# A change to a kernel

A Trainium2 kernel in Tile for eight cores. Each change is traced through the code before it is run; then its result is given, and at the end why.

## The inputs

From the reference program:

~~~python
kernel_name = 'mk_seq_preln_d2_jaxref_r4_a160ed'
~~~

The reference program's inputs, by name, type and shape, before any split over the cores:

~~~text
L0_attn_x: bfloat16 [2, 2048, 256]
L0_attn_Wqkv: bfloat16 [768, 256]
L0_attn_Wproj: bfloat16 [256, 256]
L0_attn_bproj: bfloat16 [256]
L0_ffn_gate_w: bfloat16 [8, 256]
L0_ffn_w1: bfloat16 [8, 256, 256]
L0_ffn_w3: bfloat16 [8, 256, 256]
L0_ffn_w2: bfloat16 [8, 256, 256]
L1_attn_Wq: bfloat16 [256, 256]
L1_attn_Wk: bfloat16 [256, 256]
L1_attn_Wv: bfloat16 [256, 256]
L1_attn_Wo: bfloat16 [256, 256]
L1_ffn_centroid: bfloat16 [8, 256]
L1_ffn_Wg: bfloat16 [8, 256, 684]
L1_ffn_bg: bfloat16 [8, 684]
L1_ffn_W1: bfloat16 [8, 256, 684]
L1_ffn_b1: bfloat16 [8, 684]
L1_ffn_W2: bfloat16 [8, 684, 256]
L1_ffn_b2: bfloat16 [8, 256]
~~~

## The kernel

This version passes the check below. Parts that the changes do not touch are left out, as marked.

~~~python
import math
import ml_dtypes
import numpy as np
from concourse import mybir
BF = mybir.dt.bfloat16
F32 = mybir.dt.float32
U32 = mybir.dt.uint32
AF = mybir.ActivationFunctionType
OP = mybir.AluOpType
AX = mybir.AxisListType
ALL = [list(range(8))]
CORES = ("core_a", "core_b", "hbm")
def input_shard_spec():
    return {
        "L0_attn_x": (None, CORES, None),
        "L0_ffn_w1": (CORES, None, None),
        "L0_ffn_w3": (CORES, None, None),
        "L0_ffn_w2": (CORES, None, None),
        "L1_attn_Wq": (CORES, None),
        "L1_attn_Wk": (CORES, None),
        "L1_attn_Wv": (CORES, None),
        "L1_attn_Wo": (CORES, None),
    }
def _consts():
    r = np.arange(128)
    ident = np.eye(128)
    same = (r[:, None] // 16) == (r[None, :] // 16)
# ... lines 28 to 34 left out
    iota = np.tile(np.arange(8.0)[None, :], (128, 1))
# ... lines 36 to 40 left out
def kernel(tc, ins, outs):
    nc = tc.nc
    V, S, G, T, Y = nc.vector, nc.scalar, nc.gpsimd, nc.tensor, nc.sync
# ... lines 44 to 48 left out
    with ExitStack() as es:
        cp = es.enter_context(tc.sbuf_pool(name="const", bufs=1))
# ... lines 51 to 55 left out
        ET = mybir.EngineType
        es.enter_context(tc.manual_schedule(engines={ET.PE, ET.Activation, ET.DVE, ET.Pool}))
        rot = [0]
        def pm(shape, dt, name):
            rot[0] = (rot[0] + 1) % 3
            return px(shape, dt, name) if rot[0] == 2 else pg(shape, dt, name)
        def pg(shape, dt, name):
            return pp.tile(shape, dt, name=name, tag="gu", bufs=2)
        def px(shape, dt, name):
            return pp.tile(shape, dt, name=name, tag="x", bufs=1)
        def psc(shape, dt, name):
            return pp.tile(shape, dt, name=name, tag="sc", bufs=2)
        xin = l0.tile([128, 4, 256], BF, name="xin")
        Y.dma_start(out=xin[:], in_=ins["L0_attn_x"].rearrange("b (i p) d -> p (b i) d", p=128))
        cb = cp.tile([128, 264], BF, name="cb")
        S.dma_start(out=cb[:], in_=cb_d[:, :])
        rows = l0.tile([1, 256], BF, name="rows")
        S.dma_start(out=rows[:], in_=ins["L0_attn_bproj"][:].rearrange("(o d) -> o d", o=1))
        wl = l0.tile([128, 3, 2, 256], BF, name="wl")
        wqkv = l0.tile([128, 6, 256], BF, name="wqkv", tag="wqkv")
        cf = cp.tile([128, cf_np.shape[1]], F32, name="cf")
        S.dma_start(out=cf[:], in_=cf_d[:, :])
        Y.dma_start(out=wl[:, 0], in_=ins["L0_ffn_w1"].rearrange("e (c p) d -> p (e c) d", p=128))
        S.dma_start(out=wqkv[:], in_=ins["L0_attn_Wqkv"].rearrange("(c p) d -> p c d", p=128))
        Y.dma_start(out=wl[:, 1], in_=ins["L0_ffn_w3"].rearrange("e (c p) d -> p (e c) d", p=128))
        Y.dma_start(out=wl[:, 2], in_=ins["L0_ffn_w2"].rearrange("e (c p) d -> p (e c) d", p=128))
        wa = l0.tile([128, 256], BF, name="wa")
        for m, nm in enumerate(("Wq", "Wk", "Wv", "Wo")):
            Y.dma_start(out=wa[32 * m:32 * m + 32, :], in_=ins["L1_attn_" + nm][:, :])
        wpr = l0.tile([128, 2, 256], BF, name="wpr")
        Y.dma_start(out=wpr[:], in_=ins["L0_attn_Wproj"].rearrange("(c p) d -> p c d", p=128))
        gc = cp.tile([16, 256], BF, name="gc")
        Y.dma_start(out=gc[0:8, :], in_=ins["L0_ffn_gate_w"][:, :])
        Y.dma_start(out=gc[8:16, :], in_=ins["L1_ffn_centroid"][:, :])
        brow = cp.tile([40, 768], BF, name="brow")
        V.memset(brow[:], 0.0)
        Y.dma_start(out=brow[0:8, 0:684], in_=ins["L1_ffn_bg"][:, :])
        Y.dma_start(out=brow[32:40, 0:684], in_=ins["L1_ffn_b1"][:, :])
        b2r = cp.tile([8, 256], BF, name="b2r")
        Y.dma_start(out=b2r[:], in_=ins["L1_ffn_b2"][:, :])
        ident = cb[:, 0:128]
        bsum = cb[:, 128:256]
        hsum = cb[:, 256:264]
# ... lines 99 to 105 left out
        onesb = cp.tile([1, 128], BF, name="onesb")
        V.memset(onesb[:], 1.0)
        vext = l0.tile([128, 4, 2, 129], BF, name="vext")
        V.memset(vext[:, :, :, 128:129], 1.0)
        vmes, kmes, kall, vall = [], [], [], []
        for b in range(2):
            vmes.append(cp.tile([128, 2, 16, 17], BF, name=f"vme{b}"))
            kmes.append(cp.tile([128, 2, 256], BF, name=f"kme{b}"))
            kall.append(cp.tile([128, 8, 512], BF, name=f"ka{b}"))
            vall.append(cp.tile([128, 8, 544], BF, name=f"va{b}"))
            V.memset(vmes[b][:, :, :, 16:17], 1.0)
        wg = cp.tile([128, 2, 8 * 684 + 84], BF, name="wg")
        wu = cp.tile([128, 2, 8 * 684 + 84], BF, name="wu")
        def load_gu():
            for c in range(2):
                for w, nm in ((wg, "L1_ffn_Wg"), (wu, "L1_ffn_W1")):
                    for h in range(2):
                        Y.dma_start(out=w[:, c, h * 2736:(h + 1) * 2736].rearrange("p (e h) -> p e h", e=4),
                                    in_=ins[nm][4 * h:4 * h + 4, c * 128:(c + 1) * 128, :].rearrange("e p h -> p e h"))
        x1 = cp.tile([128, 4, 256], F32, name="x1")
        x2 = cp.tile([128, 4, 256], F32, name="x2")
        neglead, lead1 = cf[:, 181:182], cf[:, 182:183]
        EPS = 1e-6
        def ln(src, n, tag):
            st = sp.tile([128, n, 6], F32, name="st", tag="st" + tag)
            mv = sp.tile([128, n, 2], F32, name="mv", tag="mv" + tag)
            for t in range(n):
                V.bn_stats(st[:, t], src(t))
            for t in range(n):
                V.bn_aggr(mv[:, t], st[:, t])
            rs = sp.tile([128, n], F32, name="rs", tag="rs" + tag)
            ve = sp.tile([128, n], F32, name="ve", tag="ve" + tag)
            V.tensor_scalar(ve[:], mv[:, :, 1], 1e-5, None, op0=OP.add)
            G.tensor_tensor(rs[:], ve[:], eneg[:, :n], op=OP.pow)
            return mv, rs
        def pw(src, expo, n, tag):
            o = sp.tile([128, n], F32, name="pw", tag="pw" + tag)
            G.tensor_tensor(o[:], src, expo[:, :n], op=OP.pow)
            return o
        def top2(lg, tag):
            m8 = sp.tile([128, 8], F32, name="m8", tag="m8" + tag)
            i8 = sp.tile([128, 8], U32, name="i8", tag="i8" + tag)
            f8 = sp.tile([128, 2], F32, name="f8", tag="f8" + tag)
            V.max(m8[:], lg)
            V.max_index(i8[:], m8[:], lg)
            V.tensor_copy(f8[:], i8[:, 0:2])
            return m8, f8
        def weights(dst, f8, th, half):
            w01 = sp.tile([128, 2], F32, name="w01", tag="w01")
            V.tensor_scalar(w01[:, 0:1], th[:], 0.5 * half, 0.5 * half, op0=OP.mult, op1=OP.add)
            V.tensor_scalar(w01[:, 1:2], th[:], -0.5 * half, 0.5 * half, op0=OP.mult, op1=OP.add)
            t1 = sp.tile([128, 8], F32, name="t1", tag="t1")
            t2 = sp.tile([128, 8], F32, name="t2", tag="t2")
            V.tensor_scalar(t1[:], iota8, f8[:, 0:1], w01[:, 0:1], op0=OP.is_equal, op1=OP.mult)
            V.tensor_scalar(t2[:], iota8, f8[:, 1:2], w01[:, 1:2], op0=OP.is_equal, op1=OP.mult)
            V.tensor_add(dst, t1[:], t2[:])
        def bcast(dst, src):
            with tc.collective(replica_groups=ALL, shared_outs=[dst[:]], sems=1) as cc:
                (r0,) = cc.sems
                n = cc.remote_dma_broadcast_einops(dst[:], src, remote_sem=r0, repeat="R p f -> S p R f")
                cc.wait_inc(r0, n, acquire=[dst[:]])
        wqkvT = l0.tile([128, 2, 768], BF, name="wqkvT")
        xnT = l0.tile([128, 2, 512], BF, name="xnT")
        wmA = l0.tile([128, 1024], BF, name="wmA")
        wmB = l0.tile([128, 768], BF, name="wmB")
        wallA = cp.tile([128, 8, 1024], BF, name="wallA", tag="wallA")
        wallB = cp.tile([128, 8, 768], BF, name="wallB", tag="wallB")
# ... lines 173 to 180 left out
        xn = l0.tile([128, 4, 256], BF, name="xn")
# ... lines 182 to 197 left out
        phk = l0.tile([128, 4, 256], BF, name="phk")
        kvs = l0.tile([128, 4, 17], F32, name="kvs")
        kva = l0.tile([128, 8, 68], F32, name="kva")
# ... lines 201 to 208 left out
        for b in range(2):
            kvp = kvps[b]
            ek = l0.tile([128, 2, 256], BF, name="ek", bufs=2)
# ... lines 212 to 215 left out
        qT = l0.tile([128, 2, 512], BF, name="qT")
        qp = psc([128, 2, 512], F32, "qp")
        kps = []
        for b in range(2):
# ... lines 220 to 224 left out
            km = l0.tile([128, 2, 8, 16], BF, name="km", bufs=2)
# ... lines 226 to 234 left out
        bbs = l0.tile([128, 256], BF, name="bbs")
# ... lines 236 to 238 left out
        eq = l0.tile([128, 2, 512], BF, name="eq", tag="wqkv")
# ... lines 240 to 252 left out
        wprT = l0.tile([128, 2, 256], BF, name="wprT")
# ... lines 254 to 258 left out
        gcT = cp.tile([128, 2, 16], BF, name="gcT")
# ... lines 260 to 263 left out
        kvr = l0.tile([128, 4, 17], F32, name="kvr")
        V.tensor_reduce(kvr[:].rearrange("p a b -> p (a b)"), kva[:].rearrange("p r f -> p f r"), axis=AX.X, op=OP.add)
        kvbd = l0.tile([128, 4, 8, 17], BF, name="kvbd")
# ... lines 267 to 269 left out
        def out0(b):
# ... lines 271 to 277 left out
            den = sp.tile([128, 2, 16], F32, name="den")
            V.tensor_scalar(den[:], o17[:, :, :, 16], 1e-6, None, op0=OP.add)
            V.reciprocal(den[:], den[:])
            oa = l0.tile([128, 2, 16, 16], BF, name="oa", bufs=2)
# ... lines 282 to 288 left out
            oT = l0.tile([128, 2, 2, 128], BF, name="oT", bufs=2)
# ... lines 290 to 297 left out
        we0 = cp.tile([128, 4, 8], F32, name="we0")
        x2Ts = {}
        def moe0_head(b):
# ... lines 301 to 303 left out
            for i in range(2):
                xm = wp.tile([128, 256], BF, name="xm", bufs=2)
# ... lines 306 to 308 left out
            x2T = wp.tile([128, 2, 256], BF, name="x2T", bufs=2)
# ... lines 310 to 316 left out
        def moe0_route(b):
# ... lines 318 to 324 left out
            m8 = sp.tile([128, 2, 8], F32, name="rm8")
            i8 = sp.tile([128, 2, 8], U32, name="ri8")
            f8 = sp.tile([128, 2, 2], F32, name="rf8")
            dif = sp.tile([128, 2], F32, name="rdif")
# ... lines 329 to 335 left out
            th = sp.tile([128, 2], F32, name="rth")
            S.activation(th[:], dif[:], AF.Tanh, scale=0.5)
            yield
            w = sp.tile([128, 2, 2], F32, name="rw")
            V.tensor_scalar(w[:, 0], th[:], 0.5 * half, 0.5 * half, op0=OP.mult, op1=OP.add)
            V.tensor_scalar(w[:, 1], th[:], -0.5 * half, 0.5 * half, op0=OP.mult, op1=OP.add)
            tk = sp.tile([128, 2, 2, 8], F32, name="rtk")
# ... lines 343 to 347 left out
        def moe0_gu(b, e):
            x2T = x2Ts[b]
            gu = psc([128, 2, 2, 256], F32, "gu")
            for k in range(2):
                for f in range(2):
                    for c in range(2):
                        T.matmul(gu[:, k, f], wallA[:, e, k * 512 + c * 256 + f * 128:k * 512 + c * 256 + f * 128 + 128], x2T[:, c], start=(c == 0), stop=(c == 1))
            sg = l0.tile([128, 2, 256], BF, name="sg", bufs=2)
            S.activation(sg[:], gu[:, 0], AF.Silu)
            hh = wp.tile([128, 2, 256], BF, name="hh", bufs=2)
            V.tensor_mul(hh[:], sg[:], gu[:, 1])
            return hh
        def moe0_dn(b, e, hh, alloc):
# ... lines 361 to 364 left out
            if alloc is pm and (b == 1 or e < 6):
                ys = l0.tile([128, 2, 256], BF, name="ys", bufs=2)
# ... lines 367 to 373 left out
        EARLY = 3
        def moe0_late(b):
            x2T = x2Ts[b]
            prev = None
            for e in range(EARLY, 8):
                gu = []
                for k in range(2):
# ... lines 381 to 385 left out
                    if k == 0:
                        th = wp.tile([128, 2, 256], BF, name="th0", bufs=2)
                        S.activation(th[:], gp[:], AF.Tanh, scale=0.5)
                        yield
                ga = wp.tile([128, 2, 256], BF, name="ga0", bufs=2)
                V.scalar_tensor_tensor(ga[:], th[:], 1.0, gu[0][:], op0=OP.add, op1=OP.mult)
                hh = wp.tile([128, 2, 256], BF, name="hh", bufs=2)
# ... lines 393 to 400 left out
        waT = cp.tile([128, 2, 4, 256], BF, name="waT")
        qpad = cp.tile([128, 2, 2, 4, 256], BF, name="qpad")
        qss = []
        qwait = [False]
        def prep(b):
            st = sp.tile([128, 2, 6], F32, name="pst")
            mv = sp.tile([128, 2, 2], F32, name="pmv")
# ... lines 408 to 411 left out
            rs = sp.tile([128, 2], F32, name="prs")
# ... lines 413 to 416 left out
            spt = wp.tile([128, 2, 256], F32, name="spt", bufs=1)
            ss = sp.tile([128, 2], F32, name="ss")
            sqj = wp.tile([128, 256], BF, name="sqj", bufs=1)
# ... lines 420 to 427 left out
            rt3 = sp.tile([128, 3, 2], F32, name="rt3")
# ... lines 429 to 435 left out
            z = sp.tile([128, 2], F32, name="z")
            w_ = sp.tile([128, 2], F32, name="w_")
            V.tensor_scalar(z[:], rt3[:, 0], 1.0 + EPS, None, op0=OP.max)
            V.tensor_add(w_[:], z[:], rt3[:, 1])
            lnw = sp.tile([128, 2], F32, name="lnw")
            d0 = sp.tile([128, 2], F32, name="d0")
            dn = sp.tile([128, 2], F32, name="dn")
# ... lines 443 to 449 left out
            fv = sp.tile([128, 2], F32, name="fv")
            V.scalar_tensor_tensor(fv[:], lnw[:], 0.001, dn[:], op0=OP.max, op1=OP.mult)
            vb = wp.tile([128, 2, 256], BF, name="vb")
# ... lines 453 to 456 left out
            vT = wp.tile([128, 2, 256], BF, name="vT")
# ... lines 458 to 463 left out
            def projmm(which):
                pr = pm([128, 2, 256], F32, "pr")
                for g in range(2):
                    for c in range(2):
                        T.matmul(pr[:, g], waT[:, c, which, g * 128:(g + 1) * 128], vT[:, c], start=(c == 0), stop=(c == 1))
                return pr
            def proj(which, pr=None):
                cl = wp.tile([128, 2, 256], BF, name="cl", bufs=2)
                pr = pr or projmm(which)
                V.tensor_scalar(cl[:], pr[:], lo5, hi5, op0=OP.max, op1=OP.min)
                sq = wp.tile([128, 2, 256], BF, name="sq", bufs=2)
                V.tensor_mul(sq[:], cl[:], cl[:])
                return cl, sq
            def lead(sq, alloc=pm):
                sm = alloc([128, 2, 256], F32, "sm")
                T.matmul(sm[:].rearrange("p g t -> p (g t)"), bsum, sq[:].rearrange("p g t -> p (g t)"), start=True, stop=True)
                x0 = wp.tile([128, 2, 256], BF, name="x0", bufs=2)
                S.activation(x0[:], sm[:], AF.Sqrt, bias=xb1)
                return x0
            def vproj():
                vp = pm([128, 2, 256], F32, "vp")
                for i in range(2):
                    for c in range(2):
                        T.matmul(vp[:, i], vT[:, c, i * 128:(i + 1) * 128], waT[:, c, 2], start=(c == 0), stop=(c == 1))
                return vp
            def kfin(x0):
                V.scalar_tensor_tensor(kmes[b][:], x0[:], neglead, clk[:], op0=OP.mult, op1=OP.add)
                bcast(kall[b], kmes[b][:].rearrange("p a b -> p (a b)"))
            def vfin(vp, cpy):
                cpy(vmes[b][:, :, :, 0:16], vp[:].rearrange("p i (h m) -> p i h m", h=16))
                bcast(vall[b], vmes[b][:].rearrange("p a b c -> p (a b c)"))
            qs = wp.tile([128, 2, 256], BF, name="qs", bufs=2)
# ... lines 496 to 512 left out
            xe = wp.tile([128, 2, 2, 8, 16], BF, name="xe", bufs=1)
            V.memset(xe[:], 0.0)
            def roots(sq, sign):
# ... lines 516 to 520 left out
                sr = sp.tile([128, 32], F32, name="sr")
# ... lines 522 to 547 left out
            bcast(kall[b], kmes[b][:].rearrange("p a b -> p (a b)"))
            qwait[0] = True
            yield
            qwait[0] = False
            yield from roots(sqq, 1.0)
            V.tensor_add(qs[:], roots_out[1][:], clq[:])
            yield
            for p_ in range(4):
                V.tensor_scalar(qpad[:, b, :, p_], qs[:], par[p_], None, op0=OP.mult)
            yield
        def drain(it):
            for _ in it:
                pass
        def chain(*its):
            for it in its:
                yield from it
        bcol = cp.tile([128, 2, 8, 6], BF, name="bcol")
        bcolf = cp.tile([128, 2, 8, 6], F32, name="bcolf")
        b1x2 = cp.tile([128, 48], F32, name="b1x2")
        csqb = cp.tile([128, 8], F32, name="csqb")
        def late_consts():
            tpb = pm([128, 6, 40], BF, "tpb")
            for c in range(6):
                T.transpose(tpb[:, c], brow[:, c * 128:(c + 1) * 128], ident[0:40, 0:40])
            yield
            for k in range(2):
                V.tensor_copy(bcol[:, k], tpb[:, :, 32 * k:32 * k + 8].rearrange("p c e -> p e c"))
            V.tensor_copy(bcolf[:], bcol[:])
            V.tensor_scalar(b1x2[:], bcolf[:, 1].rearrange("p e c -> p (e c)"), 2.0, None, op0=OP.mult)
            csq = sp.tile([16, 1], F32, name="csq")
            cj = wp.tile([16, 256], BF, name="cj")
            V.scalar_tensor_tensor(cj[:], gc[:], 1.0, gc[:], op0=OP.mult, op1=OP.mult, accum_out=csq[:])
            cdg = sp.tile([16, 16], F32, name="cdg")
            V.tensor_scalar(cdg[:], id16, csq[:], None, op0=OP.mult)
            yield
            cq_p = pm([128, 16], F32, "cq_p")
            T.matmul(cq_p[:], onesf[0:16, :], cdg[:], start=True, stop=True)
            yield
            V.tensor_copy(csqb[:], cq_p[:, 8:16])
            yield
        def idle(n):
            for _ in range(n):
                yield
        def wat_copies():
            wat = wallB[:, :, 512:768].rearrange("p r (c m e) -> p c m r e", c=2, m=4)
            for c in range(2):
                for m in range(4):
                    G.tensor_copy(waT[:, c, m].rearrange("p (r e) -> p r e", r=8), wat[:, c, m])
                yield
# ... lines 597 to 601 left out
        r0 = moe0_route(0)
# ... lines 603 to 612 left out
        moe0_dn(0, 7, hp, pm)
        drain(side)
        p0 = prep(0)
        h_ = []
        for k, _ in enumerate(p0):
            if k < EARLY:
                h_.append(moe0_gu(1, k))
            if 1 <= k <= EARLY:
                moe0_dn(1, k - 1, h_[k - 1], pm)
        e0.close()
        wqs = ExitStack()
        wq = wqs.enter_context(tc.sbuf_pool(name="work1", bufs=2, reuse_waits="tile"))
        wds = []
        def load_wd():
            for h in range(2):
                wd = cp.tile([128, 4, 6, 256], BF, name=f"wd{h}", tag=("wallB", "wallA")[h])
                wds.append(wd)
                V.memset(wd[:, :, 5], 0.0)
                for e in range(4):
                    Y.dma_start(out=wd[:, e, 0:5], in_=ins["L1_ffn_W2"][4 * h + e, 0:640].rearrange("(c p) d -> p c d", p=128))
                Y.dma_start(out=wd[0:44, :, 5], in_=ins["L1_ffn_W2"][4 * h:4 * h + 4, 640:684].rearrange("e p d -> p e d"))
            yield
        def gate_gu():
            V.memset(wg[:, :, 5472:5556], 0.0)
            V.memset(wu[:, :, 5472:5556], 0.0)
            for w in (wg, wu):
                for c in range(2):
                    for h in range(2):
                        V.tensor_copy(w[0:1, c, h * 2736:h * 2736 + 1], vall[0][0:1, 0, 0:1])
            load_gu()
        cond = []
        def flag():
            mx = sp.tile([128, 2, 2], F32, name="mx")
            for b in range(2):
                V.tensor_reduce(mx[:, 0, b:b + 1], kmes[b][:].rearrange("p a b -> p (a b)"), axis=AX.X, op=OP.min)
                yield from idle(4)
                V.tensor_reduce(mx[:, 1, b:b + 1], qss[b][:].rearrange("p a b -> p (a b)"), axis=AX.X, op=OP.max)
                yield from idle(4)
            m2 = sp.tile([128, 2], F32, name="m2")
            V.tensor_reduce(m2[:, 0:1], mx[:, 0], axis=AX.X, op=OP.min)
            V.tensor_reduce(m2[:, 1:2], mx[:, 1], axis=AX.X, op=OP.max)
            fl = cp.tile([128, 8, 2], F32, name="fl")
# ... lines 655 to 657 left out
            fm = sp.tile([128, 2], BF, name="fm")
# ... lines 659 to 664 left out
            f2_ = sp.tile([1, 2], F32, name="f2_")
# ... lines 666 to 669 left out
            bad = cp.tile([1, 1], mybir.dt.int32, name="bad")
# ... lines 671 to 677 left out
        def emit_scores(s):
            blk, g, r, c = steps[s]
            b, i = blk // 2, blk % 2
            kk = kall[b][:].rearrange("p r (g t) -> p r g t", g=2)
            sc = psc([128, 2, 4, 128], F32, "scr")
            for j in range(2):
                T.matmul(sc[:, j], kk[64 * j:64 * j + 64, r, g, c * 128:(c + 1) * 128],
                         qpad[64 * j:64 * j + 64, b, g, :, i * 128:(i + 1) * 128], start=True, stop=True)
            scs[s] = sc
        def emit_exp(s):
            pt = wq.tile([128, 2, 4, 128], BF, name="pt", bufs=3 + 2)
            S.activation(pt[:].rearrange("p a b c -> p (a b c)"), scs.pop(s)[:].rearrange("p a b c -> p (a b c)"), AF.Exp, scale=0.25)
            pts[s] = pt
        def emit_av(s):
            blk, g, r, c = steps[s]
            first = s % 32 == 0
            last = s % 32 == 31
            if first:
                avs[blk] = pp.tile([128, 16, 17], F32, name="av", tag="av", bufs=1)
            av = avs[blk]
            vv = vall[blk // 2][:].rearrange("p r (c h m) -> p r c h m", c=2, h=16)
            pt = pts.pop(s)
            for j in range(2):
                for p_ in range(4):
                    h = 8 * g + 4 * j + p_
                    T.matmul(av[:, h], pt[:, j, p_], vv[:, r, c, h], start=first, stop=(r == 7 and c == 1), skip_group_check=True)
                    first = False
            if last:
                rec = sp.tile([128, 16], F32, name="rec")
                V.reciprocal(rec[:], av[:, :, 16])
                o_sb = wq.tile([128, 16, 16], BF, name="o_sb")
                V.tensor_mul(o_sb[:], av[:, :, 0:16], rec[:].unsqueeze(2).to_broadcast([128, 16, 16]))
                osb[blk] = o_sb
        info = {}
        def pro(t, half, gap=1):
            o_sb = osb[t]
            of = o_sb[:].rearrange("p h m -> p (h m)")
            tp = px([128, 2, 128], BF, "tpo2")
            for c in range(2):
                T.transpose(tp[:, c], of[:, c * 128:(c + 1) * 128], ident)
            oT = wq.tile([128, 2, 128], BF, name="oT2", bufs=1)
            V.tensor_copy(oT[:], tp[:])
            yield
            o2 = px([128, 256], F32, "o2")
            for c in range(2):
                T.matmul(o2[:], oT[:, c], waT[:, c, 3], start=(c == 0), stop=(c == 1))
            o2s = wq.tile([128, 256], F32, name="o2s", bufs=1)
            V.tensor_copy(o2s[:], o2[:])
            junk = wq.tile([128, 256], F32, name="junk", bufs=1)
            n2 = sp.tile([128, 1], F32, name="n2")
# ... lines 728 to 733 left out
            ex = sp.tile([128, 1], F32, name="ex")
            G.tensor_tensor(ex[:], ee[:, 0:1], vn[:], op=OP.pow)
            ri = sp.tile([128, 2], F32, name="ri")
# ... lines 737 to 740 left out
            sh = sp.tile([128, 1], F32, name="sh")
# ... lines 742 to 744 left out
            s2 = sp.tile([128, 1], F32, name="s2")
# ... lines 746 to 753 left out
            yield
            yield from idle(gap)
            xm = wq.tile([128, 256], BF, name="xm2", bufs=1)
            V.tensor_scalar(xm[:], x2[:, t], mv[:, 0, 0:1], rs[:, 0:1], op0=OP.subtract, op1=OP.mult)
            yield
            tp = px([128, 2, 128], BF, "tpm2")
            for c in range(2):
                T.transpose(tp[:, c], xm[:, c * 128:(c + 1) * 128], ident)
            x3T = wq.tile([128, 2, 128], BF, name="x3T")
            V.tensor_copy(x3T[:], tp[:])
            xf = wq.tile([128, 256], F32, name="xf2", bufs=1)
            V.tensor_scalar(xf[:], x2[:, t], mv[:, 0, 0:1], rs[:, 0:1], op0=OP.subtract, op1=OP.mult)
            xsq = sp.tile([128, 1], F32, name="xsq")
            V.scalar_tensor_tensor(junk[:], xf[:], 1.0, xf[:], op0=OP.mult, op1=OP.mult, accum_out=xsq[:])
            we = sp.tile([128, 8], F32, name="we1")
            info[t] = (x3T, we)
            yield
            lp = px([128, 8], F32, "lp2")
            for c in range(2):
                T.matmul(lp[:], x3T[:, c], gcT[:, c, 8:16], start=(c == 0), stop=(c == 1))
            d2 = sp.tile([128, 8], F32, name="d2")
            V.scalar_tensor_tensor(d2[:], lp[:], -2.0, csqb[:], op0=OP.mult, op1=OP.add)
            V.tensor_scalar(d2[:], d2[:], xsq[:], 1e-12, op0=OP.add, op1=OP.max)
            m8, f8 = top2(d2[:], "d")
            ds = pw(m8[:, 0:2], epos, 2, "ds")
            yield
            yield
            dif = sp.tile([128, 1], F32, name="dif2")
            V.tensor_sub(dif[:], ds[:, 0:1], ds[:, 1:2])
            yield
            th = sp.tile([128, 1], F32, name="th")
            S.activation(th[:], dif[:], AF.Tanh, scale=0.5)
            yield
            weights(we[:], f8, th, half)
            web = sp.tile([128, 8], BF, name="web")
            V.tensor_scalar(web[:], we[:], 1.0 / half, None, op0=OP.mult)
            yield
            wtp = px([8, 128], BF, "wtp")
            T.transpose(wtp[:], web[:], ident)
            weT = sp.tile([8, 128], BF, name="weT")
            V.tensor_copy(weT[:], wtp[:])
            yield
            bp = px([128, 256], F32, "bp")
            T.matmul(bp[:], weT[:], b2r[:], start=True, stop=True)
            V.tensor_add(x2[:, t], bp[:], x2[:, t])
            yield
        def gmm(dst, w, q, x3T):
            for k in range(4):
                e, kc = divmod(4 * q + k, 6)
                c0 = e * 684 + kc * 128
                for c in range(2):
                    T.matmul(dst[:, k], w[:, c, c0:c0 + 128], x3T[:, c], start=(c == 0), stop=(c == 1))
        def pav(shape, dt, name):
            return pp.tile(shape, dt, name=name, tag="av", bufs=1)
        def down(t, e, st, alloc=px):
            we = info[t][1]
            dp = alloc([128, 256], F32, "dp1")
            for kc in range(6):
                q, k = divmod(6 * e + kc, 4)
                T.matmul(dp[:], st[q][:, k], wds[e // 4][:, e % 4, kc], start=(kc == 0), stop=(kc == 5))
            if e == 7:
                yms[t] = wq.tile([128, 256], BF, name="ym")
            V.scalar_tensor_tensor(yms[t][:] if e == 7 else x2[:, t], dp[:], we[:, e:e + 1], x2[:, t], op0=OP.mult, op1=OP.add)
        yms = {}
        def store(t):
            ym = yms[t]
            ya = wq.tile([128, 8, 256], BF, name="ya", bufs=1)
            bcast(ya, ym[:])
            ob = out[t // 2].rearrange("(r i p) d -> i p r d", r=8, i=2)
            Y.dma_start(out=ob[t % 2], in_=ya[:])
        bfl = bcol[:].rearrange("p k e c -> p k (e c)")
        bff = bcolf[:].rearrange("p k e c -> p k (e c)")
        f2 = "p a b -> p (a b)"
        use_act = [False]
        def moe1(t):
            x3T, we = info[t]
            raw, st = {}, {}
            def gate(q):
                gb, th, ub = raw.pop(q)
                if th is None:
                    hh = wq.tile([128, 4, 128], BF, name="hh1", bufs=5)
                    G.tensor_mul(hh[:], gb[:], ub[:])
                    st[q] = hh
                    return
                ga = wq.tile([128, 4, 128], BF, name="ga1")
                V.scalar_tensor_tensor(ga[:].rearrange(f2), th[:].rearrange(f2), 1.0, gb[:].rearrange(f2), op0=OP.add, op1=OP.mult)
                hh = wq.tile([128, 4, 128], BF, name="hh1", bufs=5)
                G.tensor_mul(hh[:], ga[:], ub[:])
                st[q] = hh
            for h in range(28):
                q = h // 2
                if h % 2 == 0:
                    if q < 12:
                        gp = pg([128, 4, 128], F32, "gp1")
                        gmm(gp, wg, q, x3T)
                        gb = wq.tile([128, 4, 128], BF, name="gb1")
                        act = use_act[0]
                        if act:
                            for k in range(4):
                                S.activation(gb[:, k], gp[:, k], AF.Silu, bias=bff[:, 0, 4 * q + k:4 * q + k + 1])
                        else:
                            V.tensor_add(gb[:], gp[:], bfl[:, 0, 4 * q:4 * q + 4].unsqueeze(2).to_broadcast([128, 4, 128]))
                    if 1 <= q <= 12:
                        gate(q - 1)
                elif q < 12:
                    up = pg([128, 4, 128], F32, "up1")
                    gmm(up, wu, q, x3T)
                    ub = wq.tile([128, 4, 128], BF, name="ub1")
                    if act:
                        for k in range(4):
                            S.activation(ub[:, k], up[:, k], AF.Identity, bias=b1x2[:, 4 * q + k:4 * q + k + 1], scale=2.0)
                        raw[q] = (gb, None, ub)
                    else:
                        V.tensor_add(ub[:], up[:], bfl[:, 1, 4 * q:4 * q + 4].unsqueeze(2).to_broadcast([128, 4, 128]))
                        th = wq.tile([128, 4, 128], BF, name="th1")
                        S.activation(th[:], gb[:], AF.Tanh, scale=0.5)
                        raw[q] = (gb, th, ub)
                if h >= 6 and h % 3 == 0:
                    down(t, h // 3 - 2, st)
                yield
            store(t)
            yield
        def moe1_tail(t):
            x3T, we = info[t]
            st = {}
            for q in range(14):
                if q < 12:
                    if q % 3 == 2:
                        gt, ut = pg([128, 4, 128], F32, "gt1"), pg([128, 4, 128], F32, "ut1")
                        g_, u_ = gt[:], ut[:]
                    else:
                        gu = psc([128, 2, 4, 128], F32, "gu1")
                        g_, u_ = gu[:, 0], gu[:, 1]
                    gmm(g_, wg, q, x3T)
                    gmm(u_, wu, q, x3T)
                    sg = wq.tile([128, 4, 128], BF, name="th1")
                    hh = wq.tile([128, 4, 128], BF, name="hh2", bufs=5)
                    for k in range(4):
                        S.activation(sg[:, k], g_[:, k], AF.Silu, bias=bff[:, 0, 4 * q + k:4 * q + k + 1])
                    for k in range(4):
                        V.scalar_tensor_tensor(hh[:, k], u_[:, k], bff[:, 1, 4 * q + k:4 * q + k + 1], sg[:, k], op0=OP.add, op1=OP.mult)
                    st[q] = hh
                for e in range(8):
                    if (6 * e + 5) // 4 + 2 == q:
                        down(t, e, st, pav)
                yield
            store(t)
            yield
        N = len(steps)
        sideA = chain(moe0_late(1), prep(1), flag())
        sideB = chain(load_wd(), late_consts())
        pros, moes = [], []
        emit_scores(0)
        for s in range(N):
# ... lines 908 to 910 left out
            if s == 4:
                gate_gu()
            if s >= 2 and not (qwait[0] and s < 48):
                next(sideA, None)
            if s >= 20:
                next(sideB, None)
            if s >= 32 and s % 32 == 3 + 1:
                t = s // 32 - 1
                pros.append((t, pro(t, 0.5)))
            for t, p in pros:
                next(p, None)
                if t in info and len(moes) <= t:
                    moes.append(moe1(t))
            if s == N - 1:
                use_act[0] = True
            if s % (8 if s < 112 else 4):
                for m in moes:
                    if next(m, 0) != 0:
                        break
            if s >= 3:
# ... lines 931 to 933 left out
        rest = chain(*moes)
        p = pro(3, 1.0, 0)
        npro = 0
        while 3 not in info:
            next(p)
            npro += 1
            next(rest, None)
            if npro >= 4:
                next(rest, None)
        next(p)
        pace = [2, 1, 1, 0, 1, 1]
        for q, _ in enumerate(moe1_tail(3)):
            next(rest, None)
            for _ in range(pace[q] if q < 6 else 1):
                next(p, None)
        drain(p)
        drain(rest)
        drain(sideA)
        wqs.close()
        def exact(t):
            b, i = t // 2, t % 2
            kk = kall[b][:].rearrange("p r (g t) -> p r g t", g=2)
            mx = wq.tile([128, 16, 4], F32, name="mxs")
            mq = wq.tile([128, 16], BF, name="mq")
            for h in range(16):
                g, j, p_ = h // 8, h % 8 // 4, h % 4
                for u in range(4):
                    sm = psc([128, 2, 256], F32, "smx")
# ... lines 962 to 966 left out
            nm = wq.tile([16, 16, 128], BF, name="nm")
            V.tensor_mul(nm[:], tp[:].unsqueeze(1).to_broadcast([16, 16, 128]), id16.unsqueeze(2).to_broadcast([16, 16, 128]))
            mb = wq.tile([128, 16, 128], BF, name="mb")
            for u in range(4):
                mp = pg([128, 4, 128], F32, "mp")
                T.matmul(mp[:], on16[:], nm[:, 4 * u:4 * u + 4], start=True, stop=True)
                V.tensor_copy(mb[:, 4 * u:4 * u + 4], mp[:])
            for s in range(32 * t, 32 * t + 32):
# ... lines 975 to 979 left out
            drain(pro(t, 1.0))
            drain(moe1_tail(t))
        with tc.If(cond[0] != 0):
            with tc.sbuf_pool(name="work2", bufs=1) as wq:
                on16 = wq.tile([16, 128], BF, name="on16")
                V.memset(on16[:], 1.0)
                info.clear()
                for t in range(4):
                    exact(t)
~~~

## The check

Each version is built for the chip and then run in the instruction-level simulator with its race detector on. The run must end, and the outputs must be finite and agree with the reference within bounds. A version can fail by a data race, a semaphore race, a deadlock, NaN or inf, wrong values, a read of memory that it has not written, or a refusal by the build. The simulator fills memory that was never written with NaN and refuses most reads of bytes that still belong to an earlier tile. Tile gives a tile its slot at its first write; tiles of one tag take their slots in the order in which the code first writes them, while other ready work may be reordered; a deadlock over slots is found when the kernel is built.

## Change 1, to the kernel above

~~~diff
--- before.py
+++ after.py
@@ -87,10 +87,11 @@
         gc = cp.tile([16, 256], BF, name="gc")
         Y.dma_start(out=gc[0:8, :], in_=ins["L0_ffn_gate_w"][:, :])
         Y.dma_start(out=gc[8:16, :], in_=ins["L1_ffn_centroid"][:, :])
-        brow = cp.tile([40, 768], BF, name="brow")
+        brow = cp.tile([128, 128], BF, name="brow")
         V.memset(brow[:], 0.0)
-        Y.dma_start(out=brow[0:8, 0:684], in_=ins["L1_ffn_bg"][:, :])
-        Y.dma_start(out=brow[32:40, 0:684], in_=ins["L1_ffn_b1"][:, :])
+        for k, nm in enumerate(("L1_ffn_bg", "L1_ffn_b1")):
+            Y.dma_start(out=brow[64 * k:64 * k + 42, :], in_=ins[nm][:, :].flatten()[0:5376].rearrange("(j p) -> j p", p=128))
+            Y.dma_start(out=brow[64 * k + 42:64 * k + 43, 0:96], in_=ins[nm][:, :].flatten()[5376:5472].rearrange("(o p) -> o p", o=1))
         b2r = cp.tile([8, 256], BF, name="b2r")
         Y.dma_start(out=b2r[:], in_=ins["L1_ffn_b2"][:, :])
         ident = cb[:, 0:128]
@@ -114,14 +115,17 @@
             kall.append(cp.tile([128, 8, 512], BF, name=f"ka{b}"))
             vall.append(cp.tile([128, 8, 544], BF, name=f"va{b}"))
             V.memset(vmes[b][:, :, :, 16:17], 1.0)
-        wg = cp.tile([128, 2, 8 * 684 + 84], BF, name="wg")
-        wu = cp.tile([128, 2, 8 * 684 + 84], BF, name="wu")
+        wg = cp.tile([128, 2, 43 * 128], BF, name="wg")
+        wu = cp.tile([128, 2, 43 * 128], BF, name="wu")
         def load_gu():
             for c in range(2):
                 for w, nm in ((wg, "L1_ffn_Wg"), (wu, "L1_ffn_W1")):
                     for h in range(2):
                         Y.dma_start(out=w[:, c, h * 2736:(h + 1) * 2736].rearrange("p (e h) -> p e h", e=4),
                                     in_=ins[nm][4 * h:4 * h + 4, c * 128:(c + 1) * 128, :].rearrange("e p h -> p e h"))
+        span = [(684 * e // 128, (684 * e + 683) // 128) for e in range(8)]
+        need = [b // 4 for _, b in span]
+        last_q = (43 - 1) // 4
         x1 = cp.tile([128, 4, 256], F32, name="x1")
         x2 = cp.tile([128, 4, 256], F32, name="x2")
         neglead, lead1 = cf[:, 181:182], cf[:, 182:183]
@@ -561,19 +565,17 @@
         def chain(*its):
             for it in its:
                 yield from it
-        bcol = cp.tile([128, 2, 8, 6], BF, name="bcol")
-        bcolf = cp.tile([128, 2, 8, 6], F32, name="bcolf")
-        b1x2 = cp.tile([128, 48], F32, name="b1x2")
+        bcol = cp.tile([128, 2, 43], BF, name="bcol")
+        bcolf = cp.tile([128, 2, 43], F32, name="bcolf")
         csqb = cp.tile([128, 8], F32, name="csqb")
         def late_consts():
-            tpb = pm([128, 6, 40], BF, "tpb")
-            for c in range(6):
-                T.transpose(tpb[:, c], brow[:, c * 128:(c + 1) * 128], ident[0:40, 0:40])
-            yield
+            tpb = pm([128, 128], BF, "tpb")
+            T.transpose(tpb[:], brow[:], ident)
+            yield
+            V.tensor_scalar(bcol[:, 0], tpb[:, 0:43], 0.5, None, op0=OP.mult)
+            V.tensor_copy(bcol[:, 1], tpb[:, 64:64 + 43])
             for k in range(2):
-                V.tensor_copy(bcol[:, k], tpb[:, :, 32 * k:32 * k + 8].rearrange("p c e -> p e c"))
-            V.tensor_copy(bcolf[:], bcol[:])
-            V.tensor_scalar(b1x2[:], bcolf[:, 1].rearrange("p e c -> p (e c)"), 2.0, None, op0=OP.mult)
+                V.tensor_copy(bcolf[:, k], tpb[:, 64 * k:64 * k + 43])
             csq = sp.tile([16, 1], F32, name="csq")
             cj = wp.tile([16, 256], BF, name="cj")
             V.scalar_tensor_tensor(cj[:], gc[:], 1.0, gc[:], op0=OP.mult, op1=OP.mult, accum_out=csq[:])
@@ -622,19 +624,38 @@
         e0.close()
         wqs = ExitStack()
         wq = wqs.enter_context(tc.sbuf_pool(name="work1", bufs=2, reuse_waits="tile"))
-        wds = []
+        wds = {}
         def load_wd():
-            for h in range(2):
-                wd = cp.tile([128, 4, 6, 256], BF, name=f"wd{h}", tag=("wallB", "wallA")[h])
-                wds.append(wd)
-                V.memset(wd[:, :, 5], 0.0)
-                for e in range(4):
-                    Y.dma_start(out=wd[:, e, 0:5], in_=ins["L1_ffn_W2"][4 * h + e, 0:640].rearrange("(c p) d -> p c d", p=128))
-                Y.dma_start(out=wd[0:44, :, 5], in_=ins["L1_ffn_W2"][4 * h:4 * h + 4, 640:684].rearrange("e p d -> p e d"))
+            for h, es_ in enumerate(((0, 1, 3, 4), (2, 5, 6, 7))):
+                n = sum(span[e][1] - span[e][0] + 1 for e in es_)
+                wd = cp.tile([128, n, 256], BF, name=f"wd{h}", tag=("wallB", "wallA")[h])
+                base, edges = 0, set()
+                for e in es_:
+                    j0, j1 = span[e]
+                    wds[e] = (wd, base)
+                    if 684 * e > 128 * j0:
+                        edges.add(base)
+                    edges.add(base + j1 - j0)
+                    base += j1 - j0 + 1
+                for k in sorted(edges):
+                    V.memset(wd[:, k], 0.0)
+                yield
+                for e in es_:
+                    j0, j1 = span[e]
+                    k, w = wds[e][1], ins["L1_ffn_W2"][e]
+                    r0 = 0
+                    if 684 * e > 128 * j0:
+                        r0 = 128 * (j0 + 1) - 684 * e
+                        Y.dma_start(out=wd[128 - r0:128, k], in_=w[0:r0])
+                        k += 1
+                    m = (684 - r0) // 128
+                    Y.dma_start(out=wd[:, k:k + m], in_=w[r0:r0 + 128 * m].rearrange("(c p) d -> p c d", p=128))
+                    if r0 + 128 * m < 684:
+                        Y.dma_start(out=wd[0:684 - r0 - 128 * m, k + m], in_=w[r0 + 128 * m:684])
             yield
         def gate_gu():
-            V.memset(wg[:, :, 5472:5556], 0.0)
-            V.memset(wu[:, :, 5472:5556], 0.0)
+            V.memset(wg[:, :, 5472:5504], 0.0)
+            V.memset(wu[:, :, 5472:5504], 0.0)
             for w in (wg, wu):
                 for c in range(2):
                     for h in range(2):
@@ -709,7 +730,7 @@
                 V.tensor_mul(o_sb[:], av[:, :, 0:16], rec[:].unsqueeze(2).to_broadcast([128, 16, 16]))
                 osb[blk] = o_sb
         info = {}
-        def pro(t, half, gap=1):
+        def pro(t, gap=1, last=False):
             o_sb = osb[t]
             of = o_sb[:].rearrange("p h m -> p (h m)")
             tp = px([128, 2, 128], BF, "tpo2")
@@ -761,12 +782,16 @@
                 T.transpose(tp[:, c], xm[:, c * 128:(c + 1) * 128], ident)
             x3T = wq.tile([128, 2, 128], BF, name="x3T")
             V.tensor_copy(x3T[:], tp[:])
+            x3h = x3T
+            if not last:
+                x3h = wq.tile([128, 2, 128], BF, name="x3h")
+                V.tensor_scalar(x3h[:], tp[:], 0.5, None, op0=OP.mult)
             xf = wq.tile([128, 256], F32, name="xf2", bufs=1)
             V.tensor_scalar(xf[:], x2[:, t], mv[:, 0, 0:1], rs[:, 0:1], op0=OP.subtract, op1=OP.mult)
             xsq = sp.tile([128, 1], F32, name="xsq")
             V.scalar_tensor_tensor(junk[:], xf[:], 1.0, xf[:], op0=OP.mult, op1=OP.mult, accum_out=xsq[:])
             we = sp.tile([128, 8], F32, name="we1")
-            info[t] = (x3T, we)
+            info[t] = (x3h, x3T, we, 1.0 if last else 2.0)
             yield
             lp = px([128, 8], F32, "lp2")
             for c in range(2):
@@ -784,9 +809,9 @@
             th = sp.tile([128, 1], F32, name="th")
             S.activation(th[:], dif[:], AF.Tanh, scale=0.5)
             yield
-            weights(we[:], f8, th, half)
+            weights(we[:], f8, th, 1.0)
             web = sp.tile([128, 8], BF, name="web")
-            V.tensor_scalar(web[:], we[:], 1.0 / half, None, op0=OP.mult)
+            V.tensor_copy(web[:], we[:])
             yield
             wtp = px([8, 128], BF, "wtp")
             T.transpose(wtp[:], web[:], ident)
@@ -797,20 +822,23 @@
             T.matmul(bp[:], weT[:], b2r[:], start=True, stop=True)
             V.tensor_add(x2[:, t], bp[:], x2[:, t])
             yield
-        def gmm(dst, w, q, x3T):
-            for k in range(4):
-                e, kc = divmod(4 * q + k, 6)
-                c0 = e * 684 + kc * 128
+        def chunks(q):
+            return range(4 * q, min(4 * q + 4, 43))
+        def gmm(dst, w, q, xT):
+            for k, j in enumerate(chunks(q)):
                 for c in range(2):
-                    T.matmul(dst[:, k], w[:, c, c0:c0 + 128], x3T[:, c], start=(c == 0), stop=(c == 1))
+                    T.matmul(dst[:, k], w[:, c, 128 * j:128 * j + 128], xT[:, c], start=(c == 0), stop=(c == 1))
         def pav(shape, dt, name):
             return pp.tile(shape, dt, name=name, tag="av", bufs=1)
-        def down(t, e, st, alloc=px):
-            we = info[t][1]
+        def down_mm(e, st, alloc):
             dp = alloc([128, 256], F32, "dp1")
-            for kc in range(6):
-                q, k = divmod(6 * e + kc, 4)
-                T.matmul(dp[:], st[q][:, k], wds[e // 4][:, e % 4, kc], start=(kc == 0), stop=(kc == 5))
+            wd, base = wds[e]
+            j0, j1 = span[e]
+            for j in range(j0, j1 + 1):
+                T.matmul(dp[:], st[j // 4][:, j % 4], wd[:, base + j - j0], start=(j == j0), stop=(j == j1))
+            return dp
+        def down_add(t, e, dp):
+            we = info[t][2]
             if e == 7:
                 yms[t] = wq.tile([128, 256], BF, name="ym")
             V.scalar_tensor_tensor(yms[t][:] if e == 7 else x2[:, t], dp[:], we[:, e:e + 1], x2[:, t], op0=OP.mult, op1=OP.add)
@@ -821,82 +849,91 @@
             bcast(ya, ym[:])
             ob = out[t // 2].rearrange("(r i p) d -> i p r d", r=8, i=2)
             Y.dma_start(out=ob[t % 2], in_=ya[:])
-        bfl = bcol[:].rearrange("p k e c -> p k (e c)")
-        bff = bcolf[:].rearrange("p k e c -> p k (e c)")
         f2 = "p a b -> p (a b)"
         use_act = [False]
         def moe1(t):
-            x3T, we = info[t]
+            x3h, x3T, we, _ = info[t]
             raw, st = {}, {}
-            def gate(q):
+            def gate(q, mul):
                 gb, th, ub = raw.pop(q)
-                if th is None:
-                    hh = wq.tile([128, 4, 128], BF, name="hh1", bufs=5)
-                    G.tensor_mul(hh[:], gb[:], ub[:])
-                    st[q] = hh
-                    return
+                n = len(chunks(q))
                 ga = wq.tile([128, 4, 128], BF, name="ga1")
-                V.scalar_tensor_tensor(ga[:].rearrange(f2), th[:].rearrange(f2), 1.0, gb[:].rearrange(f2), op0=OP.add, op1=OP.mult)
+                V.scalar_tensor_tensor(ga[:, :n].rearrange(f2), th[:, :n].rearrange(f2), 1.0, gb[:, :n].rearrange(f2), op0=OP.add, op1=OP.mult)
                 hh = wq.tile([128, 4, 128], BF, name="hh1", bufs=5)
-                G.tensor_mul(hh[:], ga[:], ub[:])
+                mul(hh[:, :n], ga[:, :n], ub[:, :n])
                 st[q] = hh
-            for h in range(28):
+            for h in range(2 * last_q + 6):
                 q = h // 2
+                if q <= last_q:
+                    n, j = len(chunks(q)), 4 * q
                 if h % 2 == 0:
-                    if q < 12:
+                    if use_act[0] and q <= last_q:
+                        gate(q - 1, V.tensor_mul)
+                        yield from moe1_tail(t, q, st)
+                        return
+                    if q <= last_q:
                         gp = pg([128, 4, 128], F32, "gp1")
-                        gmm(gp, wg, q, x3T)
+                        gmm(gp, wg, q, x3h)
                         gb = wq.tile([128, 4, 128], BF, name="gb1")
-                        act = use_act[0]
-                        if act:
-                            for k in range(4):
-                                S.activation(gb[:, k], gp[:, k], AF.Silu, bias=bff[:, 0, 4 * q + k:4 * q + k + 1])
-                        else:
-                            V.tensor_add(gb[:], gp[:], bfl[:, 0, 4 * q:4 * q + 4].unsqueeze(2).to_broadcast([128, 4, 128]))
-                    if 1 <= q <= 12:
-                        gate(q - 1)
-                elif q < 12:
+                        V.tensor_add(gb[:, :n], gp[:, :n], bcol[:, 0, j:j + n].unsqueeze(2).to_broadcast([128, n, 128]))
+                    if 1 <= q <= last_q + 1:
+                        gate(q - 1, G.tensor_mul)
+                elif q <= last_q:
                     up = pg([128, 4, 128], F32, "up1")
                     gmm(up, wu, q, x3T)
                     ub = wq.tile([128, 4, 128], BF, name="ub1")
-                    if act:
-                        for k in range(4):
-                            S.activation(ub[:, k], up[:, k], AF.Identity, bias=b1x2[:, 4 * q + k:4 * q + k + 1], scale=2.0)
-                        raw[q] = (gb, None, ub)
-                    else:
-                        V.tensor_add(ub[:], up[:], bfl[:, 1, 4 * q:4 * q + 4].unsqueeze(2).to_broadcast([128, 4, 128]))
-                        th = wq.tile([128, 4, 128], BF, name="th1")
-                        S.activation(th[:], gb[:], AF.Tanh, scale=0.5)
-                        raw[q] = (gb, th, ub)
-                if h >= 6 and h % 3 == 0:
-                    down(t, h // 3 - 2, st)
+                    V.tensor_add(ub[:, :n], up[:, :n], bcol[:, 1, j:j + n].unsqueeze(2).to_broadcast([128, n, 128]))
+                    th = wq.tile([128, 4, 128], BF, name="th1")
+                    S.activation(th[:, :n], gb[:, :n], AF.Tanh)
+                    raw[q] = (gb, th, ub)
+                for e in range(8):
+                    if 2 * need[e] + 5 == h:
+                        down_add(t, e, down_mm(e, st, px))
                 yield
             store(t)
             yield
-        def moe1_tail(t):
-            x3T, we = info[t]
-            st = {}
-            for q in range(14):
-                if q < 12:
-                    if q % 3 == 2:
-                        gt, ut = pg([128, 4, 128], F32, "gt1"), pg([128, 4, 128], F32, "ut1")
-                        g_, u_ = gt[:], ut[:]
+        rot3 = [0]
+        held, adds = [], []
+        def flush():
+            while adds:
+                down_add(*adds.pop())
+            while held:
+                st, p_, u_, sgs = held.pop()
+                hh = wq.tile([128, 4, 128], BF, name="hh2", bufs=6)
+                for k, j in enumerate(chunks(p_)):
+                    V.scalar_tensor_tensor(hh[:, k], u_[:, k], bcolf[:, 1, j:j + 1], sgs[k][:], op0=OP.add, op1=OP.mult)
+                st[p_] = hh
+        def moe1_tail(t, q0=0, st=None):
+            x3h, x3T, we, gs = info[t]
+            st = {} if st is None else st
+            todo = [e for e in range(8) if need[e] + 3 > q0]
+            for q in range(q0, last_q + 3):
+                nxt = None
+                if q <= last_q:
+                    rot3[0] += 1
+                    if rot3[0] % 3 == 0:
+                        g_, u_ = pg([128, 4, 128], F32, "gt1")[:], pg([128, 4, 128], F32, "ut1")[:]
                     else:
                         gu = psc([128, 2, 4, 128], F32, "gu1")
                         g_, u_ = gu[:, 0], gu[:, 1]
-                    gmm(g_, wg, q, x3T)
+                    gmm(g_, wg, q, x3h)
                     gmm(u_, wu, q, x3T)
-                    sg = wq.tile([128, 4, 128], BF, name="th1")
-                    hh = wq.tile([128, 4, 128], BF, name="hh2", bufs=5)
-                    for k in range(4):
-                        S.activation(sg[:, k], g_[:, k], AF.Silu, bias=bff[:, 0, 4 * q + k:4 * q + k + 1])
-                    for k in range(4):
-                        V.scalar_tensor_tensor(hh[:, k], u_[:, k], bff[:, 1, 4 * q + k:4 * q + k + 1], sg[:, k], op0=OP.add, op1=OP.mult)
-                    st[q] = hh
-                for e in range(8):
-                    if (6 * e + 5) // 4 + 2 == q:
-                        down(t, e, st, pav)
+                    sgs = []
+                    for k, j in enumerate(chunks(q)):
+                        sg = wq.tile([128, 128], BF, name="sg1", tag=("th1", "gb1", "ub1", "ga1")[k])
+                        S.activation(sg[:], g_[:, k], AF.Silu, bias=bcolf[:, 0, j:j + 1], scale=gs)
+                        sgs.append(sg)
+                    nxt = (st, q, u_, sgs)
+                flush()
+                if nxt:
+                    held.append(nxt)
+                while todo and need[todo[0]] + 2 <= q:
+                    while adds:
+                        down_add(*adds.pop())
+                    e = todo.pop(0)
+                    adds.append((t, e, down_mm(e, st, pav)))
                 yield
+            flush()
             store(t)
             yield
         N = len(steps)
@@ -916,13 +953,11 @@
                 next(sideB, None)
             if s >= 32 and s % 32 == 3 + 1:
                 t = s // 32 - 1
-                pros.append((t, pro(t, 0.5)))
+                pros.append((t, pro(t)))
             for t, p in pros:
                 next(p, None)
                 if t in info and len(moes) <= t:
                     moes.append(moe1(t))
-            if s == N - 1:
-                use_act[0] = True
             if s % (8 if s < 112 else 4):
                 for m in moes:
                     if next(m, 0) != 0:
@@ -931,21 +966,22 @@
                 emit_av(s - 3)
         for s in range(N - 3, N):
             emit_av(s)
+        use_act[0] = True
         rest = chain(*moes)
-        p = pro(3, 1.0, 0)
+        p = pro(3, 0, True)
+        next(rest, None)
         npro = 0
         while 3 not in info:
             next(p)
             npro += 1
-            next(rest, None)
-            if npro >= 4:
+            if npro <= 5:
                 next(rest, None)
         next(p)
-        pace = [2, 1, 1, 0, 1, 1]
+        pace = [2, 2, 2, 1]
         for q, _ in enumerate(moe1_tail(3)):
+            for _ in range(pace[q] if q < 4 else 1):
+                next(p, None)
             next(rest, None)
-            for _ in range(pace[q] if q < 6 else 1):
-                next(p, None)
         drain(p)
         drain(rest)
         drain(sideA)
@@ -977,7 +1013,7 @@
                 V.tensor_sub(sc[:].rearrange("p j q t -> p (j q) t"), sc[:].rearrange("p j q t -> p (j q) t"), mb[:, 8 * g:8 * g + 8])
                 emit_exp(s)
                 emit_av(s)
-            drain(pro(t, 1.0))
+            drain(pro(t, 1, True))
             drain(moe1_tail(t))
         with tc.If(cond[0] != 0):
             with tc.sbuf_pool(name="work2", bufs=1) as wq:
~~~

### Trace

1. Diff in order.
 - `brow` becomes [128,128], filled by four DMAs (rows 0..42 and 64..106).
 - `wg`/`wu` shrink to 43*128 columns; `span`, `need`, `last_q` are new.
 - `bcol`/`bcolf` become [128,2,43], `b1x2` goes, and there is one transpose `tpb`.
 - `wds` becomes a dict over two tiles in tags wallB and wallA, with an added yield.
 - The `gate_gu` memsets shorten.
 - `pro` loses `half`, gains `last` and the tile `x3h`; `info` holds four items.
 - `gmm` and `down` are re-indexed by global chunk.
 - `moe1` can turn into `moe1_tail` midway; `held`, `adds` and `rot3` are shared; `sg1` uses four old tags; `hh2` has 6 bufs.
 - The end loop is repaced, and `exact` calls `pro(t, 1, True)`.

2. Biases. 8*684 = 5472 = 42*128 + 96. Rows 64k..64k+41 take 5376 values and row 64k+42 takes 96; the memset covers the rest. Transposed, `tpb[p, 64k+j]` = flat[128j+p]. Input and output are both BF, `ident` is 128 by 128, and VectorE may read 2-byte PSUM. `bcol[:, 0]` holds bg/2, `bcol[:, 1]` holds b1, and `bcolf` holds both unscaled. `b1x2`, `bfl` and `bff` have no printed reader left.

3. Gate and up weights. `load_gu` writes columns 0..5471 and the memset 5472..5503. Chunk 42 ends at 5504, the tile's exact width, so no column is unwritten or outside.

4. Spans: e0 0..5, e1 5..10, e2 10..16, e3 16..21, e4 21..26, e5 26..32, e6 32..37, e7 37..42. Lengths are 6,6,7,6,6,7,6,6, and `need` = 1,2,4,5,6,8,9,10. Tile h=0 (0,1,3,4) has 24 chunks, 12288 B, equal to `wallB` at 8*768*2. Tile h=1 (2,5,6,7) has 26 chunks, 13312 B, under `wallA` at 16384.

5. Down rows. e0: r0=0, m=5, rest 44. e1: r0 = 768-684 = 84, `wd[44:128]`, m = 600//128 = 4, rest 88, 6 chunks. e2: r0=40, m=5, rest 4, 7 chunks. e5: r0=36, m=5, rest 8, 7 chunks. e7: r0=76, m=4, rest 96, 6 chunks. Every partial chunk is in `edges` and is zeroed first, so a chunk shared by two experts meets zero rows for the foreign one. Nothing in `wd` stays unwritten.

6. Does the new `load_wd` order conflict with `wallA` readers? Steps: s=20 memsets wd0; s=21 DMAs wd0 and memsets wd1; s=22 DMAs wd1. The old code wrote both at s=20, so wd1 now comes later relative to `moe0_late(1)`, which is the safe direction. `wds` is complete at s=22; the first `down_mm` comes after s=36.

7. `late_consts` moves from s=21 to s=23, and `tpb` lives across one yield. Could a `sideA` segment in between take `tpb`'s slot and consume it on V before `tpb`'s copies, making a cycle? With the rotation of 3, the `pm` call reusing that slot is the third after `tpb`, so one segment that allocates only through `pm` would need three. The printed `prep` helpers allocate at most one each; segments in left-out lines of `prep`, `roots` and `moe0_late` cannot be counted. This stays a small open risk. `csqb` and `bcol` are done by about s=26, ahead of their first use.

8. Arithmetic of `moe1`. x3h = x/2, so gb = (g+bg)/2. `S.activation(..., AF.Tanh)` at scale 1 gives tanh(g/2), and (th+1)*gb = silu(g). `ub` = u+b1 without the old factor 2, and `weights(..., 1.0)` drops the old half. In the tail for t=2, `scale=gs`=2 on x/2 with the unscaled `bcolf` restores g; for `last`, x3h = x3T and gs = 1. All agree.

9. `moe1` loop: range(2*10+6) = 0..25. `gate(q)` is at h=2q+2, down e at h=2*need+5: 7, 9, 13, 15, 17, 21, 23, 25. e7 at h=25 is the last trip, and `gate(10)` ran at h=22. For q=10, n=3; all reads use `:n`. hh1 with 5 slots: `gate(7)` at h=16 reuses q=2, last read by e2 at h=13; `gate(10)` at h=22 reuses q=5, last read by e4 at h=17. No cycle.

10. moe1(2) starts near s=109 and gets at most about 18 trips by s=127, so h is at most about 18 and q0 at most about 9. `raw[q0 - 1]` was set at h=2*q0-1, so `gate(q0 - 1, V.tensor_mul)` finds it. Downs done by h<2q satisfy need+3<=q; `todo` takes need+3>q0, the exact complement. `st` is passed on. `return` prevents a second `store`.

11. Shared `held` and `adds`: entries carry their own `st` or `t`, so a flush from the other tail writes the right dictionary. At most one item is held when new `sg1` tiles are written. The two slots per tag hold it and the new one, and the next write waits for V reads already issued. PSUM likewise: sc, sc, then a gu pair, with the older item read before its slot returns. `av` has one buffer, and `while adds` precedes each `down_mm`.

12. hh2 with 6 slots: in a lone tail, hh2(7) reuses q=1, last read by e1 in iteration 4. rest gets 1 + 5 trips first, enough for q0=9 to run 9..12 and end. If it lags a little, its last two or three live tiles plus the first few of tail(3) still fit in 6.

13. Is `we` written before its read in tail(3)? After `info[3]`, `next(p)` issues lp/top2. Pace 2,2,2 issues (empty, dif), (tanh, weights), (weT, bp and the x2 add). The first `down_mm` is in iteration 3 and its `down_add` follows later. `we` and x2 are ready.

14. In `exact`, `wq` is the bufs=1 pool, so `sg1` has one slot per tag while one item is held. S's activation for q+1 then waits for V's read for q, which is issued later in code but on another queue; that read needs only S(q), PE(q) and an hh2 slot (explicit 6). It does not wait for S(q+1), so the engine orders make no cycle. `held` and `adds` are empty on entry because each tail ends in `flush()`.

15. Space: +1024 (x3h) +1024 (hh2), against -1280 (`brow`), -416 (`wg`, `wu`), -192, -20 and -40. Net about +100 B; the total cannot be formed from the printed lines.

16. New operands: each `scalar_tensor_tensor` has one PSUM input, a [128,1] F32 scalar and an SBUF tensor, which the Trainium skill's PSUM page allows (at most one PSUM tensor input). GpSimd's multiplies see only SBUF. Compute slices start at partition 0; only DMAs start elsewhere.

17. No certain fault remains. The riskiest new access is the interleaved tails' `hh2`/`sg1` reuse, closed by `flush()` running each trip before `held.append`. The remaining doubt is the shifted `tpb` slot and the one-slot `sg1` in `exact`, either of which would be a deadlock at build. The forecast is a pass.

Verdict before the run: it passes the check (chance of passing: 77 in 100).

### Result

The version passed the check.

## Why change 1 passed

A near version deadlocked:

~~~text
concourse.bass_interp.DeadlockException: Deadlock detected!
Tile dp1_4082 (needed by I-4083, InstMatmult from kernel.py::838) is waiting for a slot of tag 'av' of pool 'ps' (bufs=1); all of that tag's slots are held by av_3323.
If the tiles on a line above must be live at the same time, raise bufs= for their tag or give some of them another tag.
Core 0, ins I-4084, InstMatmult from kernel.py::838 deadlocked waiting for instruction I-4083, InstMatmult from kernel.py::838 to start in instruction I-4084
Core 0, ins I-4085, InstMatmult from kernel.py::838 deadlocked waiting for instruction I-4084, InstMatmult from kernel.py::838 to start in instruction I-4085
[cut]
~~~

From that version to this one (the hunks that bear on the fault; 2 others are left out):

~~~diff
--- before.py
+++ after.py
@@ -957,6 +959,4 @@
                 if t in info and len(moes) <= t:
                     moes.append(moe1(t))
-            if s == N - 1:
-                use_act[0] = True
             if s % (8 if s < 112 else 4):
                 for m in moes:
@@ -967,4 +967,5 @@
         for s in range(N - 3, N):
             emit_av(s)
+        use_act[0] = True
         rest = chain(*moes)
         p = pro(3, 0, True)
~~~

It could most easily have broken at the moment `moe1(2)` turns into `moe1_tail`. The tail sends its downs through `pav`, tag "av" with `bufs=1`, which block 3's attention accumulator also uses. That accumulator stays live until the last `emit_av` has issued its `V.reciprocal` and `V.tensor_mul`.

The line that keeps it right is `use_act[0] = True` placed after `for s in range(N - 3, N): emit_av(s)`.

The near version set it under `if s == N - 1`, before that step's `next(m, 0)`. An even trip then entered the tail, whose first iteration can issue a `down_mm` when an expert has `need` equal to q0 - 2. The last four `emit_av` calls come later in code, so PE, in program order, reaches `dp1` first. `dp1` waits for the slot, and the matmuls that would finish the accumulator are behind it. The message says this: `dp1_4082` waits for tag 'av', held by `av_3323`. That the holder is block 3's accumulator is likely, from its name.

The kernel before the change set the flag early too, but its `moe1` kept `down` on the default `px`, so tag "av" was untouched. Sharing `held` and `adds` guards interleaved tails; no run isolates it.

On a chip. No chip run of this version is shown, and a pass in the simulator leaves that open.

The trace in hindsight. The forecast was right, but the trace never tested the deciding place. Step 11 says "`av` has one buffer, and `while adds` precedes each `down_mm`", which covers only down tiles against each other, not the attention tile in the same slot. Step 1 folds the moved `use_act` line into "The end loop is repaced".

Step 16's "each `scalar_tensor_tensor` has one PSUM input" is too wide: the one in `gate` reads `th` and `gb` from SBUF and takes the immediate 1.0, which is legal too. Recounted and holding: spans, row splits, the down trips 7 to 25, the net of about 100 B, the `pace` segments.

Step 10's "about 18 trips" and step 12's q0=9 rest on left-out lines of `pro`. The result settles step 7's `tpb` doubt and step 14's one-slot `sg1` doubt for the build.

To carry over. When a change lets a side stream allocate from a one-slot PSUM tag that another loop still uses, check that every instruction finishing and reading the older tile is issued before the stream's first tile from that tag.
